# A change to a kernel

A Trainium2 kernel in Tile for eight cores. Each change is traced through the code before it is run; then its result is given, and at the end why.

## The inputs

From the reference program:

~~~python
kernel_name = 'mk_audio_tower_d1_tok_audfeat512_r4_ec619f'
~~~

The reference program's inputs, by name, type and shape, before any split over the cores:

~~~text
x: bfloat16 [32, 125, 64]
L0_tok_kernel: bfloat16 [9, 64, 128]
L0_tok_bias: bfloat16 [128]
L0_attn_Wk: bfloat16 [128, 128]
L0_attn_bk: bfloat16 [128]
L0_attn_Wv: bfloat16 [128, 128]
L0_attn_bv: bfloat16 [128]
L0_attn_Wq: bfloat16 [128, 128]
L0_attn_bq: bfloat16 [128]
L0_attn_Wo: bfloat16 [128, 128]
L0_attn_bo: bfloat16 [128]
L0_ffn_gate_w: bfloat16 [8, 128]
L0_ffn_base_w1: bfloat16 [8, 256, 128]
L0_ffn_spline_w1: bfloat16 [8, 256, 128, 8]
L0_ffn_scaler_w1: bfloat16 [8, 256, 128]
L0_ffn_base_w2: bfloat16 [8, 256, 128]
L0_ffn_spline_w2: bfloat16 [8, 256, 128, 8]
L0_ffn_scaler_w2: bfloat16 [8, 256, 128]
L0_ffn_base_w3: bfloat16 [8, 128, 256]
L0_ffn_spline_w3: bfloat16 [8, 128, 256, 8]
L0_ffn_scaler_w3: bfloat16 [8, 128, 256]
~~~

## The kernel

This version passes the check below.

~~~python
import contextlib
import numpy as np
import concourse.bass as bass
import concourse.tile as tile
from concourse import mybir
from concourse.kernels.custom_comms.mesh import tile_mesh_allgather_device
AF = mybir.ActivationFunctionType
OP = mybir.AluOpType
BF = mybir.dt.bfloat16
FH = mybir.dt.float16
F32 = mybir.dt.float32
I32 = mybir.dt.int32
U32 = mybir.dt.uint32
SH = ("core_a", "core_b", "hbm")
ALL = [list(range(8))]
T = 117
NB = 4
NT = T * NB
E = 8
P = 128
GR = ((0, 64), (64, 96), (96, 112), (112, 120), (120, 128))
def input_shard_spec():
    spec = {"x": (SH, None, None)}
    for w in ("1", "2", "3"):
        spec["L0_ffn_base_w" + w] = (SH, None, None)
        spec["L0_ffn_scaler_w" + w] = (SH, None, None)
        spec["L0_ffn_spline_w" + w] = (SH, None, None, None)
    return spec
def kernel(tc, ins, outs):
    nc = tc.nc
    out = outs[0]
    ctx = contextlib.ExitStack()
    with ctx:
        cst = ctx.enter_context(tc.sbuf_pool(name="cst", bufs=1))
        mw = ctx.enter_context(tc.sbuf_pool(name="mw", bufs=1))
        wstk = contextlib.ExitStack()
        ctx_c = contextlib.ExitStack()
        raw = wstk.enter_context(tc.sbuf_pool(name="raw", bufs=1))
        dp = ctx.enter_context(tc.tile_pool(name="dp", bufs=1, space=bass.MemoryType.DRAM))
        ps = ctx.enter_context(tc.psum_pool(name="ps", bufs=6))
        V = nc.vector
        A = nc.scalar
        G = nc.gpsimd
        PE = nc.tensor
        def psum(shape, dt=F32):
            return ps.tile(shape, dt, tag="ps", name="ps")
        ii = np.arange(T)
        dd = ii[None, :] - ii[:, None]
        mask_np = np.where(dd > 0, 0.1 * np.power(0.9, np.maximum(dd - 1, 0)), 0.0).astype(np.float32)
        cen_np = np.arange(10) - 4.5
        cols = [
            np.eye(P),
            np.pad(mask_np, ((0, P - T), (0, 0))),
            np.tile(np.arange(8)[None, :], (P, 1)),
            np.tile(cen_np[None, :], (P, 1)),
            np.tile(-cen_np[None, :], (P, 1)),
            np.zeros((P, 0)),
            np.zeros((P, 0)),
            np.tile(((7 - np.arange(8)) / 16.0)[None, :], (P, 1)),
            np.tile(np.repeat([lo + 1 for lo, _ in GR], E)[None, :], (P, 1)),
            np.tile(np.repeat([hi - lo for lo, hi in GR], E)[None, :], (P, 1)),
            np.tile(np.array([1e9, 1e9] + [hi - lo + 0.5 for lo, hi in GR] + [0.5])[None, :], (P, 1)),
        ]
        offs = np.cumsum([0] + [c.shape[1] for c in cols])
        ctab = nc.inline_tensor(np.ascontiguousarray(np.concatenate(cols, axis=1).astype(np.float32)))
        cp = cst.tile([P, int(offs[-1])], F32, name="cp")
        itab = nc.inline_tensor(np.concatenate([np.eye(P), np.tile(np.arange(1, 129)[None, :], (P, 1)),
                                                np.pad((dd > 0).astype(np.float32), ((0, P - T), (0, 0)))], axis=1).astype(mybir.dt.np(BF)))
        cb = cst.tile([P, 2 * P + T], BF, name="cb")
        A.dma_start(cb[:], itab[:, :])
        ident = cb[:, 0:P]
        iota1 = cb[:, P:2 * P]
        tri = cb[:T, 2 * P:]
        dw = np.arange(125)[:, None] - np.arange(T)[None, :]
        btab = nc.inline_tensor(((dw >= 0) & (dw < 9)).astype(np.float32))
        band = raw.tile([125, T], F32, name="band")
        def cc(i, p=P):
            return cp[:p, int(offs[i]):int(offs[i + 1])]
        identf = cc(0)
        dmask = cc(1, T)
        iota8 = cc(2)
        cen = cc(3)
        ncen = cc(4)
        ones = cst.tile([P, P], BF, name="ones")
        V.memset(ones[:], 1.0)
        warm = cst.tile([1, 1], F32, name="warm")
        A.activation(warm[:], ones[0:1, 0:1], AF.Silu)
        xd = [raw.tile([125, 2, 128], BF, name="xd%d" % i) for i in range(2)]
        for i in range(2):
            V.memset(xd[i][96:125, :, 64:128], 0.0)
            nc.sync.dma_start(xd[i][:, :, 0:64], ins["x"][2 * i:2 * i + 2].rearrange("b t c -> t b c"))
            A.dma_start(xd[i][0:124, :, 64:128], ins["x"][2 * i:2 * i + 2, 1:125, :].rearrange("b t c -> t b c"))
        kern = raw.tile([P, 4, 128], BF, name="kern")
        kern8 = raw.tile([64, 128], BF, name="kern8")
        kr = ins["L0_tok_kernel"]
        raw1 = raw.tile([P, 2, P, 8], BF, name="raw1")
        raw2 = raw.tile([P, 2, P, 8], BF, name="raw2")
        raw3 = raw.tile([P, 2, P, 8], BF, name="raw3")
        bs = [raw.tile([P, 2, P], BF, name="bs%d" % i) for i in range(3)]
        sc = [raw.tile([P, 2, P], BF, name="sc%d" % i) for i in range(3)]
        def small_w(eng, dst, nm, w, hf):
            src = ins["L0_ffn_%s_w%d" % (nm, w)][0]
            if w < 3:
                eng.dma_start(dst[:, hf], src[P * hf:P * hf + P])
            else:
                eng.dma_start(dst[:], src.rearrange("o (fh i) -> o fh i", i=P))
        S = nc.sync
        A.dma_start(kern8[:], kr[8])
        A.dma_start(band[:], btab[:, :])
        S.dma_start(kern[:], kr[0:8].rearrange("(j two) c f -> (two c) j f", two=2))
        for hf in range(2):
            sl = slice(P * hf, P * hf + P)
            small_w(S, sc[0], "scaler", 1, hf)
            S.dma_start(raw1[:, hf], ins["L0_ffn_spline_w1"][0, sl])
            small_w(S, sc[1], "scaler", 2, hf)
            S.dma_start(raw2[:, hf], ins["L0_ffn_spline_w2"][0, sl])
            small_w(S, bs[0], "base", 1, hf)
            small_w(S, bs[1], "base", 2, hf)
        S.dma_start(cp[:], ctab[:, :])
        small_w(S, sc[2], "scaler", 3, 0)
        small_w(S, bs[2], "base", 3, 0)
        S.dma_start(raw3[:], ins["L0_ffn_spline_w3"][0].rearrange("o (fh i) c -> o fh i c", i=P))
        tokb = raw.tile([T, 128], BF, name="tokb")
        bob = raw.tile([T, 128], BF, name="bob")
        wq_ = raw.tile([P, P], BF, name="wq_")
        wk_ = raw.tile([P, P], BF, name="wk_")
        wv_ = raw.tile([P, P], BF, name="wv_")
        wo_ = raw.tile([P, P], BF, name="wo_")
        bcol = raw.tile([P, 3], BF, name="bcol")
        gw = raw.tile([E, P], BF, name="gw")
        G.dma_start(tokb[:], ins["L0_tok_bias"][:].partition_broadcast(T))
        G.dma_start(bob[:], ins["L0_attn_bo"][:].partition_broadcast(T))
        G.dma_start(wk_[:], ins["L0_attn_Wk"][:, :])
        G.dma_start(wq_[:], ins["L0_attn_Wq"][:, :])
        G.dma_start(wv_[:], ins["L0_attn_Wv"][:, :])
        G.dma_start(wo_[:], ins["L0_attn_Wo"][:, :])
        for j, n in enumerate(("bk", "bq", "bv")):
            G.dma_start(bcol[:, j:j + 1], ins["L0_attn_" + n][:].unsqueeze(1))
        G.dma_start(gw[:], ins["L0_ffn_gate_w"][:, :])
        def small(n, shape, dt=F32):
            return cst.tile(shape, dt, name=n)
        HB = range(2)
        xT, pcs = [], []
        xsq = raw.tile([125, NB, 64], F32, name="xsq")
        xss = small("xss", [125, NB])
        for i in HB:
            sl = slice(2 * i, 2 * i + 2)
            V.tensor_tensor(xsq[:, sl], xd[i][:, :, 0:64], xd[i][:, :, 0:64], op=OP.mult)
            V.tensor_reduce(xss[:, sl], xsq[:, sl], axis=mybir.AxisListType.X, op=OP.add)
        for i in HB:
            pt = psum([P, 2, P], BF)
            for b in range(2):
                PE.transpose(pt[:, b, 0:125], xd[i][:, b], ident[:125, :125])
            xt_ = raw.tile([P, 2, 125], BF, name="xT%d" % i)
            V.tensor_copy(xt_[:], pt[:, :, 0:125])
            xT.append(xt_)
        wE = [cst.tile([P, E, 2, 9, P], BF, name="wE%d" % i) for i in range(2)]
        w3E = [cst.tile([P, E, 9, P], BF, name="w3E%d" % i) for i in range(2)]
        mW = [mw.tile([P, 2, 9, P], BF, name="mW%d" % i, tag="m%d" % i) for i in range(2)]
        mW3 = [mw.tile([P, 9, P], BF, name="mW3%d" % i, tag="n%d" % i) for i in range(2)]
        scT = [raw.tile([P, 2, P], BF, name="scT%d" % i) for i in range(3)]
        def prep_sc(w, js):
            n = len(js)
            pt = psum([P, 2, P], BF)
            for k, j in enumerate(js):
                PE.transpose(pt[:, k], sc[w][:, j], ident[:])
            A.copy(scT[w][:, js[0]:js[0] + n], pt[:, 0:n])
        def prep_bs(w, js):
            pt = psum([P, 2, P], BF)
            for k, j in enumerate(js):
                PE.transpose(pt[:, k], bs[w][:, j], ident[:])
            for k, j in enumerate(js):
                dst = mW[j][:, w, 8] if w < 2 else mW3[j][:, 8]
                A.copy(dst, pt[:, k])
        def prep_spline(w, j):
            src = (raw1, raw2, raw3)[w]
            pt = psum([P, 8, P], BF)
            for c in range(8):
                PE.transpose(pt[:, c], src[:, j, :, c], ident[:])
            dst = mW[j][:, w, 0:8] if w < 2 else mW3[j][:, 0:8]
            V.tensor_tensor(dst, pt[:], scT[w][:, j:j + 1].broadcast_to([P, 8, P]), op=OP.mult)
        cx = ctx_c.enter_context(tc.collective(replica_groups=ALL, shared_outs=[wE[0][:], wE[1][:], w3E[0][:], w3E[1][:]], sems=4))
        PAT = "R p w s o -> S p R w s o"
        pw = psum([T, NB])
        PE.matmul(pw[:], band[:], xss[:], start=True, stop=True)
        prep_sc(0, (0,))
        prep_spline(0, 0)
        prep_sc(1, (0,))
        prep_spline(1, 0)
        prep_bs(0, (0,))
        prep_bs(1, (0,))
        cx.remote_dma_broadcast_einops(wE[0][:], mW[0][:], remote_sem=cx.sems[0], repeat=PAT)
        for i in HB:
            pc = psum([T, 2, P])
            for b in range(2):
                for j in range(4):
                    PE.matmul(pc[:, b], xT[i][:, b, 2 * j:2 * j + T], kern[:, j], start=(j == 0), stop=False)
                PE.matmul(pc[:, b], xT[i][0:64, b, 8:8 + T], kern8[:], start=False, stop=True)
            pcs.append(pc)
        def rsqrt(y, x, tmp):
            V.tensor_scalar(y.bitcast(I32), x.bitcast(I32), -0.5, float(0x5f3759df), op0=OP.mult, op1=OP.add)
            for _ in range(2):
                V.tensor_tensor(tmp, y, y, op=OP.mult)
                V.scalar_tensor_tensor(tmp, tmp, -0.5, x, op0=OP.mult, op1=OP.mult)
                V.scalar_tensor_tensor(y, tmp, 1.5, y, op0=OP.add, op1=OP.mult)
        wr = small("wr", [T, NB])
        wsq = small("wsq", [T, NB])
        wt = small("wt", [T, NB])
        V.tensor_scalar(wsq[:], pw[:], 1e-30, None, op0=OP.max)
        rsqrt(wr[:], wsq[:], wt[:])
        V.scalar_tensor_tensor(wt[:], wr[:], -1e-7, wr[:], op0=OP.mult, op1=OP.mult)
        V.tensor_tensor(wr[:], wr[:], wt[:], op=OP.add)
        V.tensor_scalar(wr[:], wr[:], 1.0, 1.0 / (1.0 + 1e-7), op0=OP.min, op1=OP.mult)
        h, hbo, th1 = [], [], []
        for i in HB:
            t_ = raw.tile([T, 2, P], F32, name="th1_%d" % i)
            for b in range(2):
                A.activation(t_[:, b], pcs[i][:, b], AF.Tanh, scale=wr[:, 2 * i + b:2 * i + b + 1])
            th1.append(t_)
        for i in HB:
            h_ = raw.tile([T, 2, P], F32, name="h%d" % i)
            V.tensor_tensor(h_[:], th1[i][:], tokb[:].unsqueeze(1).broadcast_to([T, 2, P]), op=OP.add)
            V.tensor_scalar(h_[:], h_[:], 0.0, None, op0=OP.max)
            h.append(h_)
        def layernorm(dsts, srcs, n):
            mvs, rss = [], []
            for i in HB:
                st = small("st%s%d" % (n, i), [T, 2, 6])
                mv = small("mv%s%d" % (n, i), [T, 2, 2])
                rs = small("rs%s%d" % (n, i), [T, 2])
                for b in range(2):
                    V.bn_stats(st[:, b], srcs[i][:, b])
                for b in range(2):
                    V.bn_aggr(mv[:, b], st[:, b])
                ve = small("ve%s%d" % (n, i), [T, 2])
                tm = small("tm%s%d" % (n, i), [T, 2])
                V.tensor_scalar(ve[:], mv[:, :, 1], 1e-5, None, op0=OP.add)
                rsqrt(rs[:], ve[:], tm[:])
                mvs.append(mv)
                rss.append(rs)
            for i in HB:
                for b in range(2):
                    V.tensor_scalar(dsts[i][:, b], srcs[i][:, b], mvs[i][:, b, 0:1], rss[i][:, b:b + 1],
                                    op0=OP.subtract, op1=OP.mult)
        xn = [raw.tile([T, 2, P], BF, name="xn%d" % i) for i in HB]
        layernorm(xn, h, "1")
        for i in HB:
            hb_ = raw.tile([T, 2, P], F32, name="hbo%d" % i)
            G.tensor_tensor(hb_[:], h[i][:], bob[:].unsqueeze(1).broadcast_to([T, 2, P]), op=OP.add)
            hbo.append(hb_)
        prep_sc(0, (1,))
        prep_spline(0, 1)
        prep_sc(1, (1,))
        prep_spline(1, 1)
        prep_bs(0, (1,))
        prep_bs(1, (1,))
        cx.remote_dma_broadcast_einops(wE[1][:], mW[1][:], remote_sem=cx.sems[1], repeat=PAT)
        prep_sc(2, (0, 1))
        prep_bs(2, (0, 1))
        for j in range(2):
            prep_spline(2, j)
            cx.remote_dma_broadcast_einops(w3E[j][:], mW3[j][:], remote_sem=cx.sems[2 + j], repeat="R p s o -> S p R s o")
        for i, dst in enumerate((wE[0], wE[1], w3E[0], w3E[1])):
            cx.wait_inc(cx.sems[i], 16, acquire=[dst[:]])
        ctx_c.close()
        wvT = raw.tile([P, P], BF, name="wvT")
        wvo = raw.tile([P, P], BF, name="wvo")
        bvo = raw.tile([1, P], BF, name="bvo")
        gwT = raw.tile([P, E], F32, name="gwT")
        pt = psum([P, P], BF)
        PE.transpose(pt[:], wv_[:], ident[:])
        A.copy(wvT[:], pt[:])
        pt = psum([P, P])
        PE.matmul(pt[:], wvT[:], wo_[:], start=True, stop=True)
        A.copy(wvo[:], pt[:])
        pt = psum([1, P])
        PE.matmul(pt[:], bcol[:, 2:3], wo_[:], start=True, stop=True)
        A.copy(bvo[:], pt[:])
        pt = psum([P, E], BF)
        PE.transpose(pt[:], gw[:], ident[:E, :E])
        V.tensor_copy(gwT[:], pt[:])
        xnT, kT, qT, vo, sT = [], [], [], [], []
        for i in HB:
            pt = psum([P, 2, P], BF)
            for b in range(2):
                PE.transpose(pt[:, b, 0:T], xn[i][:, b], ident[:T, :T])
            t_ = raw.tile([P, 2, T], BF, name="xnT%d" % i)
            A.copy(t_[:], pt[:, :, 0:T])
            xnT.append(t_)
        for i in HB:
            pk = psum([P, 2, T])
            PE.matmul(pk[:], wk_[:], xnT[i][:], start=True, stop=True)
            pq = psum([P, 2, T])
            PE.matmul(pq[:], wq_[:], xnT[i][:], start=True, stop=True)
            k_ = raw.tile([P, 2, T], BF, name="kT%d" % i)
            q_ = raw.tile([P, 2, T], BF, name="qT%d" % i)
            A.activation(k_[:], pk[:], AF.Identity, bias=bcol[:, 0:1])
            V.tensor_scalar(q_[:], pq[:], bcol[:, 1:2], None, op0=OP.add)
            kT.append(k_)
            qT.append(q_)
        for i in HB:
            pS = psum([T, 2, T])
            for b in range(2):
                PE.matmul(pS[:, b], kT[i][:, b], qT[i][:, b], start=True, stop=True)
            s_ = raw.tile([T, 2, T], BF, name="sT%d" % i)
            V.tensor_tensor(s_[:], pS[:], dmask.unsqueeze(1).broadcast_to([T, 2, T]), op=OP.mult)
            sT.append(s_)
            pv = psum([T, 2, P])
            for b in range(2):
                PE.matmul(pv[:, b], xnT[i][:, b], wvo[:], start=True, stop=False)
                PE.matmul(pv[:, b], ones[0:1, 0:T], bvo[:], start=False, stop=True)
            v_ = raw.tile([T, 2, P], BF, name="vo%d" % i)
            A.copy(v_[:], pv[:])
            vo.append(v_)
        acc = raw.tile([T, NB, P], F32, name="acc")
        h2 = [acc[:, 2 * i:2 * i + 2] for i in HB]
        for i in HB:
            pa = psum([T, 2, P])
            for b in range(2):
                PE.matmul(pa[:, b], sT[i][:, b], vo[i][:, b], start=True, stop=True)
            V.tensor_tensor(h2[i], pa[:], hbo[i][:], op=OP.add)
        hd = dp.tile([NT, P], F32, name="hd")
        ghd = dp.tile([NT, 2], F32, name="ghd")
        nc.sync.dma_start(hd[:].rearrange("(b t) f -> t b f", b=NB), acc[:])
        acc2 = cst.tile([T, NB, P], F32, name="acc2")
        nc.sync.dma_start(acc2[:], hd[:].rearrange("(p j) f -> p j f", j=NB))
        ghp = cst.tile([T, NB, 2], F32, name="ghp")
        xt = [raw.tile([T, 2, P], F32, name="xt%d" % i) for i in HB]
        layernorm(xt, h2, "2")
        xtT = raw.tile([P, NB, T], F32, name="xtT")
        xv16 = cst.tile([P, NB, T], FH, name="xv16")
        xb = cst.tile([P, NB, T], BF, name="xb")
        lg = small("lg", [T, NB, E])
        for i in HB:
            sl = slice(2 * i, 2 * i + 2)
            pt = psum([P, 2, T])
            for b in range(2):
                PE.transpose(pt[:, b], xt[i][:, b], identf[:T, :T])
            A.activation(xv16[:, sl], pt[:], AF.Copy, scale=2.5)
            V.tensor_copy(xtT[:, sl], pt[:])
            A.activation(xb[:, sl], pt[:], AF.Silu)
        pg = psum([T, NB, E])
        for b in range(NB):
            PE.matmul(pg[:, b], xtT[:, b], gwT[:], start=True, stop=True)
        xtb = cst.tile([T, NB, P], BF, name="xtb")
        for i in HB:
            G.tensor_copy(xtb[:, 2 * i:2 * i + 2], xt[i][:])
        wstk.close()
        wk = ctx.enter_context(tc.sbuf_pool(name="wk", bufs=2, reuse_waits="tile"))
        xs = wk.tile([P, 8, NT], FH, name="xs", bufs=1)
        gfm = wk.tile([P, 5, 8, 2, 64], FH, name="gfm", bufs=1)
        gbm = wk.tile([P, 5, 2, 64], BF, name="gbm", bufs=1)
        lstk = contextlib.ExitStack()
        wl = lstk.enter_context(tc.sbuf_pool(name="wl", bufs=4, reuse_waits="tile"))
        ys = [ps.tile([T, NB, P], F32, tag="y%d" % k, name="y%d" % k, bufs=1) for k in range(2)]
        SQ6 = float(6.0 ** -0.5)
        SQ46 = float((4.0 / 6.0) ** 0.5)
        U16 = mybir.dt.uint16
        EPE = mybir.EngineType.PE
        EDV = mybir.EngineType.DVE
        RS = OP.subtract
        class Basis:
            def __init__(self, pool, v16, c0, nci, nact, n):
                self.v16, self.c0, self.nci, self.nact = v16, c0, nci, nact
                self.t, self.a, self.a2, self.s2 = [pool.tile([P, nci, n], FH, name=tg) for tg in ("bt", "ba", "ba2", "bs2")]
            def abs(self):
                absact(self.t, self.v16, self.c0, self.nact)
            def pre(self):
                absdve(self.t, self.v16, self.c0, self.nact, self.nci)
                V.tensor_scalar(self.a[:], self.t[:], 2.0, 2.0, op0=OP.min, op1=RS)
                V.tensor_scalar(self.t[:], self.t[:], 1.0, 1.0, op0=OP.min, op1=RS)
            def sq(self):
                A.activation(self.a2[:], self.a[:], AF.Square, scale=SQ6)
                A.activation(self.s2[:], self.t[:], AF.Square, scale=SQ46)
            def out(self, eng, dst):
                eng.tensor_tensor(dst, self.s2[:], self.a2[:], op=RS)
            def cube(self):
                V.tensor_tensor(self.a2[:], self.a2[:], self.a[:], op=OP.mult)
                V.tensor_tensor(self.s2[:], self.s2[:], self.t[:], op=OP.mult)
        def absact(t, v16, c0, nact):
            for c in range(nact):
                A.activation(t[:, c], v16, AF.Abs, bias=ncen[:, c0 + c:c0 + c + 1])
        def absdve(t, v16, c0, nact, nci):
            for c in range(nact, nci):
                V.tensor_scalar(t[:, c], v16, cen[:, c0 + c:c0 + c + 1], None, op0=RS)
            if nact < nci:
                ti = t[:, nact:].bitcast(U16)
                V.tensor_scalar(ti, ti, 0x7fff, None, op0=OP.bitwise_and)
        cnt = small("cnt", [P, E])
        c8 = small("c8", [P, E])
        ci8 = small("ci8", [P, E], U32)
        top = small("top", [T, NB, E])
        tix = small("tix", [T, NB, E], U32)
        sel = small("sel", [T, NB, E], BF)
        idx = small("idx", [T, NB, 2])
        hif = small("hif", [P, E])
        gd = small("gd", [T, NB, 1])
        nn = small("nn", [T, NB, 2])
        oh = small("oh", [T, NB, 2, E])
        ohs = small("ohs", [T, NB, E], BF)
        csp = small("csp", [T, NB, E], BF)
        eq5 = small("eq5", [P, 5, E])
        tb5 = small("tb5", [P, 5, E])
        base_e = small("base_e", [P, E])
        size_e = small("size_e", [P, E])
        posw = small("posw", [T, NB, E])
        val = small("val", [T, NB, E])
        poh = small("poh", [T, NB, 2, E])
        slot = small("slot", [T, NB, 2])
        ovf = small("ovf", [1, E], I32)
        ovn = small("ovn", [1, 1], I32)
        gh = small("gh", [T, NB, 2])
        gu = small("gu", [T, NB, 2])
        hreg = []
        prp = []
        i8b = cc(2, T).unsqueeze(1).broadcast_to([T, NB, E])
        def bE(x):
            return x[:T].unsqueeze(1).broadcast_to([T, NB, E])
        def gate_top():
            V.tensor_copy(lg[:], pg[:])
            for b in range(NB):
                V.max(top[:, b], lg[:, b])
            V.tensor_tensor(sel[:], lg[:], top[:, :, 1:2].broadcast_to([T, NB, E]), op=OP.is_ge)
        def gate_count():
            pcn = psum([P, E])
            for b in range(NB):
                PE.matmul(pcn[:], ones[:T, :], sel[:, b], start=(b == 0), stop=(b == NB - 1))
            return pcn
        def gate_rank(pcn):
            V.tensor_tensor(cnt[:], pcn[:], cc(7), op=OP.add)
            V.max(c8[:], cnt[:])
            V.max_index(ci8[:], c8[:], cnt[:])
            for k in range(2):
                hreg.append(nc.values_load(ci8[0:1, k:k + 1], engines=[EPE, EDV], min_val=0, max_val=7))
        def fillers():
            for b in range(NB):
                yield V.max_index(tix[:, b], top[:, b], lg[:, b])
            V.tensor_tensor(gd[:], top[:, :, 1:2], top[:, :, 0:1], op=RS)
            A.activation(gd[:], gd[:], AF.Tanh, scale=0.5)
            yield V.tensor_copy(idx[:], tix[:, :, 0:2])
            yield V.tensor_copy(hif[:], ci8[:])
            yield V.tensor_tensor(oh[:], cc(2, T).unsqueeze(1).unsqueeze(1).broadcast_to([T, NB, 2, E]),
                                  idx[:].unsqueeze(3).broadcast_to([T, NB, 2, E]), op=OP.is_equal)
            yield V.tensor_scalar(nn[:, :, 0:1], gd[:], -0.5, 0.5, op0=OP.mult, op1=OP.add)
            yield V.tensor_scalar(nn[:, :, 1:2], gd[:], 0.5, 0.5, op0=OP.mult, op1=OP.add)
            yield V.tensor_tensor(ohs[:], oh[:, :, 0], oh[:, :, 1], op=OP.add)
            yield V.tensor_tensor(eq5[:], hif[:, 2:7].unsqueeze(2).broadcast_to([P, 5, E]),
                                  iota8.unsqueeze(1).broadcast_to([P, 5, E]), op=OP.is_equal)
            for b in range(1, NB):
                yield V.tensor_tensor(csp[:, b], csp[:, b - 1], ohs[:, b - 1], op=OP.add)
            pr = psum([T, NB, E])
            PE.matmul(pr[:], tri[:], ohs[:], start=True, stop=False)
            PE.matmul(pr[:], ones[:T, :T], csp[:], start=False, stop=True)
            yield V.tensor_tensor(tb5[:], eq5[:], cc(8).rearrange("p (r e) -> p r e", e=E), op=OP.mult)
            yield V.tensor_reduce(base_e[:], tb5[:].rearrange("p r e -> p e r"), axis=mybir.AxisListType.X, op=OP.add)
            yield V.tensor_tensor(tb5[:], eq5[:], cc(9).rearrange("p (r e) -> p r e", e=E), op=OP.mult)
            yield V.tensor_reduce(size_e[:], tb5[:].rearrange("p r e -> p e r"), axis=mybir.AxisListType.X, op=OP.add)
            yield V.tensor_copy(posw[:], pr[:])
            for k in range(2):
                yield V.scalar_tensor_tensor(gu[:, :, k], idx[:, :, 0], hif[:T, k:k + 1], nn[:, :, 0], op0=OP.is_equal, op1=OP.mult)
                yield V.scalar_tensor_tensor(gh[:, :, k], idx[:, :, 1], hif[:T, k:k + 1], nn[:, :, 1], op0=OP.is_equal, op1=OP.mult)
            yield V.tensor_tensor(val[:], posw[:], bE(base_e), op=OP.add)
            yield V.tensor_tensor(posw[:], posw[:], bE(size_e), op=OP.is_lt)
            yield V.scalar_tensor_tensor(gh[:], gh[:], -1.0, gu[:], op0=OP.mult, op1=RS)
            yield V.tensor_tensor(val[:], val[:], posw[:], op=OP.mult)
            yield V.tensor_tensor(ovf[:], c8[0:1], cc(10, 1), op=OP.is_gt)
            yield V.tensor_tensor(poh[:], oh[:], val[:].unsqueeze(2).broadcast_to([T, NB, 2, E]), op=OP.mult)
            yield V.tensor_reduce(ovn[:], ovf[:], axis=mybir.AxisListType.X, op=OP.max)
            yield V.tensor_reduce(slot[:], poh[:], axis=mybir.AxisListType.X, op=OP.add)
        fl = fillers()
        def fill(n):
            for _ in range(n):
                next(fl, None)
        xbf = xb[:].rearrange("p b t -> p (b t)")
        xvf = xv16[:].rearrange("p b t -> p (b t)")
        def l1mm(pps, tasks, s, first, last):
            for ti, (reg, ob) in enumerate(tasks):
                for w in range(2):
                    PE.matmul(pps[ti][w][:], wE[ob][:, bass.ds(reg, 1), w, s, :].rearrange("p a o -> p (a o)"),
                              xs[:, s] if s < 8 else xbf, start=first, stop=last)
        def l1ev(pp, ob, i):
            hv = mw.tile([P, NT], F32, name="hv", tag="n%d" % i)
            hv16 = wk.tile([P, NT], FH, name="hv16")
            t1 = wk.tile([P, NT], F32, name="t1", bufs=1)
            A.activation(t1[:], pp[0][:], AF.Copy, scale=2.5)
            V.tensor_tensor(hv[:], t1[:], pp[1][:], op=OP.mult)
            V.tensor_scalar(hv16[:], hv[:], -6.0, 6.0, op0=OP.max, op1=OP.min)
            return hv, hv16
        def w3prep(reg, fh, par):
            wp = mw.tile([P, 13, P], BF, name="wp", tag="m%d" % par)
            wt = wt_pool.tile([P, 10, P], FH, name="wt", bufs=1)
            wq = wt_pool.tile([P, 10, P], BF, name="wq", bufs=2)
            V.memset(wp[:, 0:2], 0.0)
            V.memset(wp[:, 10:12], 0.0)
            V.tensor_copy(wp[:, 2:10].unsqueeze(1), w3E[fh][:, bass.ds(reg, 1), 0:8])
            V.tensor_scalar(wp[:, 12:13], w3E[fh][:, bass.ds(reg, 1), 8], -1.0, None, op0=OP.mult)
            G.tensor_tensor(wt[:], wp[:, 0:10], wp[:, 2:12], op=OP.add)
            G.tensor_tensor(wt[:], wt[:], wp[:, 1:11], op=RS)
            G.tensor_tensor(wq[:], wt[:], wp[:, 1:11], op=RS)
            return wp, wq
        def every4(f, j):
            return f.rearrange("p (t j) -> p j t", j=NB)[:, j]
        class L3:
            def __init__(self, y, hvs, ws, nacts, first, last):
                self.y, self.hvs, self.first, self.last = y, hvs, first, last
                self.wp, self.wq = ws
                self.s, self.q = [None, None], [None, None]
                self.nacts = nacts
            def silu(self):
                self.hb = wk.tile([P, NT], BF, name="hb")
                A.activation(self.hb[:], self.hvs[0][:], AF.Silu, scale=0.4)
            def abs(self, g):
                self.s[g] = wt_pool.tile([P, 5, NT], FH, name="ts", bufs=3)
                self.q[g] = wt_pool.tile([P, 5, NT], FH, name="tq", bufs=3)
                absact(self.s[g], self.hvs[1][:], 5 * g, self.nacts[g])
            def pre(self, g):
                s_ = self.s[g]
                absdve(s_, self.hvs[1][:], 5 * g, self.nacts[g], 5)
                V.tensor_scalar(s_[:], s_[:], 1.0, 1.0, op0=OP.min, op1=RS)
            def sq(self, g):
                A.activation(self.q[g][:], self.s[g][:], AF.Square, scale=SQ6)
            def cube(self, g):
                V.tensor_tensor(self.q[g][:], self.q[g][:], self.s[g][:], op=OP.mult)
            def mm(self, lhs, w, first, fin):
                for b in range(NB):
                    PE.matmul(self.y[:, b], every4(lhs, b), w, start=(first and b == 0), stop=(fin and b == NB - 1))
            def mm0(self):
                self.mm(self.hb[:], self.wp[:, 12], self.first, False)
            def tents(self, g):
                for c in range(5):
                    ci = 5 * g + c
                    if 1 <= ci <= 8:
                        self.mm(self.s[g][:, c], self.wp[:, 1 + ci], False, False)
            def cubes(self, g):
                fin = self.last and g == 1
                for b in range(NB):
                    for c in range(5):
                        PE.matmul(self.y[:, b], every4(self.q[g][:, c], b), self.wq[:, 5 * g + c], start=False,
                                  stop=(fin and b == NB - 1 and c == 4))
        def addy(y, g, dst=None):
            for b in range(NB):
                V.scalar_tensor_tensor((dst or acc2)[:, b], y[:, b], g(b), acc2[:, b], op0=OP.mult, op1=OP.add)
        SETS = [0, 1, 1, 1, 1]
        def cold_zero():
            G.memset(gbm[:, 1:].rearrange("p g h w -> p (g h w)").bitcast(F32), 0.0)
            for gi in range(1, 5):
                G.memset(gfm[:, gi].rearrange("p s h w -> p (s h w)").bitcast(F32), 0.0)
        def cold_gates():
            for k, g_ in enumerate((Gs, Gb)):
                for b in range(NB):
                    V.tensor_scalar(g_[:, b], iota1[:T], slot[:, b, k:k + 1], nn[:, b, k:k + 1], op0=OP.is_equal, op1=OP.mult)
            V.tensor_tensor(Gs[:], Gs[:], Gb[:], op=OP.add)
            V.tensor_scalar(Gb[:], Gs[:], 0.0, None, op0=OP.is_gt)
        def cold_gather():
            px = psum([P, P])
            for b in range(NB):
                PE.matmul(px[:], xtb[:, b], Gb[:, b], start=(b == 0), stop=(b == NB - 1))
            A.activation(gx16[:], px[:], AF.Copy, scale=2.5)
            for gi, (lo, hi) in enumerate(GR):
                o = 64 * SETS[gi]
                A.activation(gbm[:, gi, 0, lo - o:hi - o], px[:, lo:hi], AF.Silu)
            ppt = psum([64, 2, NB, P], BF)
            for st_ in range(2):
                for b in range(NB):
                    PE.transpose(ppt[:, st_, b, 0:T], Gs[:, b, 64 * st_:64 * st_ + 64], ident[:T, :T])
            A.copy(PT[:], ppt[:, :, :, 0:T])
        def cold_write(f, half):
            for gi, (lo, hi) in enumerate(GR):
                o = 64 * SETS[gi]
                V.tensor_tensor(gfm[:, gi, :, half, lo - o:hi - o], f.s2[:, :, lo:hi], f.a2[:, :, lo:hi], op=RS)
        def cold_l1(ob):
            p1 = psum([64, 2, 2, P])
            for gi in range(5):
                for s in (8, 0, 1, 2, 3, 4, 5, 6, 7):
                    PE.matmul(p1[:, SETS[gi]], gfm[:, gi, s, 0, :] if s < 8 else gbm[:, gi, 0, :],
                              wE[ob][:, bass.ds(cregs[gi], 1), :, s, :].rearrange("p a w o -> p (a w) o"),
                              start=(gi == 0 and s == 8), stop=(gi == 4 and s == 7))
            return p1
        def cold_ev(p1, ob):
            t1 = wk.tile([64, 2, P], F32, name="ct1", tag="t1", bufs=1)
            A.activation(t1[:], p1[:, :, 0], AF.Copy, scale=2.5)
            V.tensor_tensor(hg[:, :, ob], t1[:], p1[:, :, 1], op=OP.mult)
        def cold_mid():
            pT = psum([P, 2, 2, 64])
            for ob in range(2):
                for st_ in range(2):
                    PE.transpose(pT[:, ob, st_], hg[:, st_, ob], identf[:64, :64])
            V.tensor_scalar(chv16[:].rearrange("p a (s w) -> p a s w", s=2), pT[:], -6.0, 6.0, op0=OP.max, op1=OP.min)
            for gi, (lo, hi) in enumerate(GR):
                o = 64 * SETS[gi]
                A.activation(gbm[:, gi, :, lo - o:hi - o], pT[:, :, SETS[gi], lo - o:hi - o], AF.Silu, scale=0.4)
        def cold_l3():
            p3 = psum([64, 2, P])
            for gi in range(5):
                for fh in range(2):
                    for s in (8, 0, 1, 2, 3, 4, 5, 6, 7):
                        PE.matmul(p3[:, SETS[gi]], gfm[:, gi, s, fh, :] if s < 8 else gbm[:, gi, fh, :],
                                  w3E[fh][:, bass.ds(cregs[gi], 1), s, :].rearrange("p a o -> p (a o)"),
                                  start=(gi == 0 and fh == 0 and s == 8), stop=(gi == 4 and fh == 1 and s == 7))
            yc = wk.tile([64, 2, P], BF, name="yc", bufs=1)
            A.copy(yc[:], p3[:])
            p5 = psum([T, NB, P])
            for b in range(NB):
                for st_ in range(2):
                    PE.matmul(p5[:, b], every4(PT[:, st_].rearrange("s b t -> s (b t)"), b), yc[:, st_], start=(st_ == 0), stop=(st_ == 1))
            return p5
        def basis(g):
            return Basis(wl, xvf, 1 + 2 * g, 2, (2, 1, 1, 1)[g], NT)
        def bout(f, g, eng):
            f.out(eng, xs[:, 2 * g:2 * g + 2])
        V.memset(csp[:, 0], 0.0)
        f0, f1 = basis(0), basis(1)
        f0.abs()
        f1.abs()
        gate_top()
        pcn = gate_count()
        f0.pre()
        f0.sq()
        gate_rank(pcn)
        T01 = [(hreg[0], 0), (hreg[1], 0)]
        pps = [[psum([P, NT]) for _ in range(2)] for _ in range(2)]
        l1mm(pps, T01, 8, True, False)
        f2 = basis(2)
        f2.abs()
        f1.pre()
        f1.sq()
        f0.cube()
        bout(f0, 0, G)
        f3 = basis(3)
        f3.abs()
        fill(4)
        f2.pre()
        f2.sq()
        f1.cube()
        bout(f1, 1, G)
        l1mm(pps, T01, 0, False, False)
        l1mm(pps, T01, 1, False, False)
        f3.pre()
        f3.sq()
        f2.cube()
        bout(f2, 2, V)
        l1mm(pps, T01, 2, False, False)
        l1mm(pps, T01, 3, False, False)
        f3.cube()
        bout(f3, 3, V)
        l1mm(pps, T01, 4, False, False)
        l1mm(pps, T01, 5, False, False)
        l1mm(pps, T01, 6, False, False)
        l1mm(pps, T01, 7, False, True)
        lstk.close()
        wt_pool = ctx.enter_context(tc.sbuf_pool(name="wt", bufs=1, reuse_waits="tile"))
        Gs = wt_pool.tile([T, NB, P], BF, name="Gs")
        Gb = wt_pool.tile([T, NB, P], BF, name="Gb")
        PT = wt_pool.tile([64, 2, NB, T], BF, name="PT")
        gx16 = wt_pool.tile([P, P], FH, name="gx16")
        hg = wt_pool.tile([64, 2, 2, P], F32, name="hg")
        chv16 = wt_pool.tile([P, 2, P], FH, name="chv16")
        def l1all(k):
            pp = [[psum([P, NT]) for _ in range(2)]]
            for si, s_ in enumerate((8, 0, 1, 2, 3, 4, 5, 6, 7)):
                l1mm(pp, [(hreg[k], 1)], s_, si == 0, si == 8)
            return pp[0]
        cold_zero()
        hv0 = l1ev(pps[0], 0, 0)
        hv1 = l1ev(pps[1], 0, 1)
        pp2 = l1all(0)
        pp3 = l1all(1)
        fill(99)
        nc.sync.dma_start(ghd[:].rearrange("(b t) k -> t b k", b=NB), gh[:])
        nc.sync.dma_start(ghp[:], ghd[:].rearrange("(p j) k -> p j k", j=NB))
        NA = (3, 3)
        t0 = L3(ys[0], hv0, w3prep(hreg[0], 0, 0), NA, True, False)
        t0.abs(0)
        cold_gates()
        t0.silu()
        cold_gather()
        t0.pre(0)
        t0.sq(0)
        cf = Basis(wt_pool, gx16[:], 1, 8, 4, P)
        cf.abs()
        cf.pre()
        cf.sq()
        t0.abs(1)
        t0.cube(0)
        cf.cube()
        cold_write(cf, 0)
        t0.mm0()
        t0.tents(0)
        cregs = [nc.values_load(ci8[0:1, k:k + 1], engines=[EPE], min_val=0, max_val=7) for k in range(2, 7)]
        t0.pre(1)
        t0.sq(1)
        c1 = cold_l1(0)
        t0.cube(1)
        t0.tents(1)
        t1_ = L3(ys[1], hv1, w3prep(hreg[1], 0, 1), NA, True, False)
        t1_.abs(0)
        t1_.silu()
        t0.cubes(0)
        t1_.pre(0)
        t1_.sq(0)
        cold_ev(c1, 0)
        c1 = cold_l1(1)
        t0.cubes(1)
        t1_.abs(1)
        t1_.cube(0)
        t1_.mm0()
        t1_.tents(0)
        t1_.pre(1)
        t1_.sq(1)
        hv2 = l1ev(pp2, 1, 0)
        cold_ev(c1, 1)
        cold_mid()
        cg = Basis(wt_pool, chv16[:, 0], 1, 8, 4, P)
        cg.abs()
        t1_.cube(1)
        cg.pre()
        cg.sq()
        t1_.tents(1)
        t1_.cubes(0)
        t1_.cubes(1)
        cg.cube()
        cold_write(cg, 0)
        cg = Basis(wt_pool, chv16[:, 1], 1, 8, 4, P)
        cg.abs()
        cg.pre()
        cg.sq()
        t2 = L3(ys[0], hv2, w3prep(hreg[0], 1, 0), NA, False, True)
        t2.abs(0)
        t2.silu()
        t2.pre(0)
        t2.sq(0)
        cg.cube()
        cold_write(cg, 1)
        t2.abs(1)
        t2.cube(0)
        t2.mm0()
        t2.tents(0)
        p5 = cold_l3()
        t2.cubes(0)
        t2.pre(1)
        t2.sq(1)
        hv3 = l1ev(pp3, 1, 1)
        t3 = L3(ys[1], hv3, w3prep(hreg[1], 1, 1), NA, False, True)
        t3.silu()
        t3.abs(0)
        t2.cube(1)
        t2.tents(1)
        t2.cubes(1)
        t3.pre(0)
        t3.sq(0)
        t3.abs(1)
        V.tensor_tensor(acc2[:], acc2[:], p5[:], op=OP.add)
        t3.cube(0)
        t3.mm0()
        t3.tents(0)
        t3.cubes(0)
        t3.pre(1)
        t3.sq(1)
        addy(ys[0], lambda b: ghp[:, b, 0:1])
        t3.cube(1)
        t3.tents(1)
        t3.cubes(1)
        res = cst.tile([T, NB, P], BF, name="res")
        addy(ys[1], lambda b: ghp[:, b, 1:2], res)
        allr = wE[0][:T].rearrange("p e w s o -> p (e w s o)")[:, 0:E * NB * P].rearrange("p (r b f) -> p r b f", r=E, b=NB)
        fin = ctx.enter_context(tc.collective(replica_groups=ALL, shared_outs=[allr], sems=1))
        ova = nc.values_load(ovn[0:1, 0:1], min_val=0, max_val=1)
        with tc.If(ova > 0):
            og = small("og", [T, NB, 2])
            ogr = small("ogr", [T, NB])
            ogt = small("ogt", [T, NB])
            er = small("er", [P, 1])
            ogp = small("ogp", [T, NB])
            addy(ys[1], lambda b: ghp[:, b, 1:2])
            V.tensor_tensor(poh[:], oh[:], posw[:].unsqueeze(2).broadcast_to([T, NB, 2, E]), op=OP.mult)
            V.tensor_reduce(og[:], poh[:], axis=mybir.AxisListType.X, op=OP.add)
            V.tensor_scalar(og[:], og[:], -1.0, 1.0, op0=OP.mult, op1=OP.add)
            V.tensor_tensor(og[:], og[:], nn[:], op=OP.mult)
            with tc.For_i(2, 8) as it:
                fr = nc.values_load(ovf[0:1, bass.ds(it, 1)], min_val=0, max_val=1)
                with tc.If(fr > 0):
                    reg = nc.values_load(ci8[0:1, bass.ds(it, 1)], engines=[EPE, EDV], min_val=0, max_val=7)
                    V.tensor_copy(er[:], hif[:, bass.ds(it, 1)])
                    V.scalar_tensor_tensor(ogr[:], idx[:, :, 0], er[:T, 0:1], og[:, :, 0], op0=OP.is_equal, op1=OP.mult)
                    V.scalar_tensor_tensor(ogt[:], idx[:, :, 1], er[:T, 0:1], og[:, :, 1], op0=OP.is_equal, op1=OP.mult)
                    V.scalar_tensor_tensor(ogr[:], ogr[:], -1.0, ogt[:], op0=OP.mult, op1=RS)
                    for ob in range(2):
                        pp = [[psum([P, NT]) for _ in range(2)]]
                        for si, s_ in enumerate((8, 0, 1, 2, 3, 4, 5, 6, 7)):
                            l1mm(pp, [(reg, ob)], s_, si == 0, si == 8)
                        tt = L3(ys[0], l1ev(pp[0], ob, ob), w3prep(reg, ob, ob), (2, 2), ob == 0, ob == 1)
                        tt.silu()
                        tt.mm0()
                        for g in range(2):
                            tt.abs(g)
                            tt.pre(g)
                            tt.sq(g)
                            tt.tents(g)
                            tt.cube(g)
                            tt.cubes(g)
                    nc.sync.dma_start(ghd[:, 0:1].rearrange("(b t) k -> t (b k)", b=NB), ogr[:])
                    nc.sync.dma_start(ogp[:], ghd[:, 0:1].rearrange("(p j) k -> p (j k)", j=NB))
                    addy(ys[0], lambda b: ogp[:, b:b + 1])
            V.tensor_copy(res[:], acc2[:])
        fin.remote_dma_broadcast_einops(allr, res[:], remote_sem=fin.sems[0], repeat="R p b f -> S p R b f")
        fin.wait_inc(fin.sems[0], 16, acquire=[allr])
        nc.sync.dma_start(out[:, :, :].rearrange("b t f -> (b t) f").rearrange("(r p j) f -> p r j f", r=E, j=NB), allr)
~~~

## The check

Each version is built for the chip and then run in the instruction-level simulator with its race detector on. The run must end, and the outputs must be finite and agree with the reference within bounds. A version can fail by a data race, a semaphore race, a deadlock, NaN or inf, wrong values, a read of memory that it has not written, or a refusal by the build. The simulator fills memory that was never written with NaN and refuses most reads of bytes that still belong to an earlier tile. Tile gives a tile its slot at its first write; tiles of one tag take their slots in the order in which the code first writes them, while other ready work may be reordered; a deadlock over slots is found when the kernel is built.

## Change 1, to the kernel above

~~~diff
--- before.py
+++ after.py
@@ -312,7 +312,7 @@
             v_ = raw.tile([T, 2, P], BF, name="vo%d" % i)
             A.copy(v_[:], pv[:])
             vo.append(v_)
-        acc = raw.tile([T, NB, P], F32, name="acc")
+        acc = cst.tile([T, NB, P], F32, name="acc")
         h2 = [acc[:, 2 * i:2 * i + 2] for i in HB]
         for i in HB:
             pa = psum([T, 2, P])
@@ -322,8 +322,6 @@
         hd = dp.tile([NT, P], F32, name="hd")
         ghd = dp.tile([NT, 2], F32, name="ghd")
         nc.sync.dma_start(hd[:].rearrange("(b t) f -> t b f", b=NB), acc[:])
-        acc2 = cst.tile([T, NB, P], F32, name="acc2")
-        nc.sync.dma_start(acc2[:], hd[:].rearrange("(p j) f -> p j f", j=NB))
         ghp = cst.tile([T, NB, 2], F32, name="ghp")
         xt = [raw.tile([T, 2, P], F32, name="xt%d" % i) for i in HB]
         layernorm(xt, h2, "2")
@@ -347,7 +345,7 @@
             G.tensor_copy(xtb[:, 2 * i:2 * i + 2], xt[i][:])
         wstk.close()
         wk = ctx.enter_context(tc.sbuf_pool(name="wk", bufs=2, reuse_waits="tile"))
-        xs = wk.tile([P, 8, NT], FH, name="xs", bufs=1)
+        xs = wk.tile([P, 8, NT], FH, name="xs", tag="xs", bufs=1)
         gfm = wk.tile([P, 5, 8, 2, 64], FH, name="gfm", bufs=1)
         gbm = wk.tile([P, 5, 2, 64], BF, name="gbm", bufs=1)
         lstk = contextlib.ExitStack()
@@ -483,7 +481,8 @@
             hv16 = wk.tile([P, NT], FH, name="hv16")
             t1 = wk.tile([P, NT], F32, name="t1", bufs=1)
             A.activation(t1[:], pp[0][:], AF.Copy, scale=2.5)
-            V.tensor_tensor(hv[:], t1[:], pp[1][:], op=OP.mult)
+            V.tensor_tensor(hv[:].rearrange("p (j t) -> p j t", j=NB), t1[:].rearrange("p (t j) -> p j t", j=NB),
+                            pp[1][:].rearrange("p (t j) -> p j t", j=NB), op=OP.mult)
             V.tensor_scalar(hv16[:], hv[:], -6.0, 6.0, op0=OP.max, op1=OP.min)
             return hv, hv16
         def w3prep(reg, fh, par):
@@ -523,7 +522,7 @@
                 V.tensor_tensor(self.q[g][:], self.q[g][:], self.s[g][:], op=OP.mult)
             def mm(self, lhs, w, first, fin):
                 for b in range(NB):
-                    PE.matmul(self.y[:, b], every4(lhs, b), w, start=(first and b == 0), stop=(fin and b == NB - 1))
+                    PE.matmul(self.y[:, b], lhs[:, b * T:b * T + T], w, start=(first and b == 0), stop=(fin and b == NB - 1))
             def mm0(self):
                 self.mm(self.hb[:], self.wp[:, 12], self.first, False)
             def tents(self, g):
@@ -535,7 +534,7 @@
                 fin = self.last and g == 1
                 for b in range(NB):
                     for c in range(5):
-                        PE.matmul(self.y[:, b], every4(self.q[g][:, c], b), self.wq[:, 5 * g + c], start=False,
+                        PE.matmul(self.y[:, b], self.q[g][:, c, b * T:b * T + T], self.wq[:, 5 * g + c], start=False,
                                   stop=(fin and b == NB - 1 and c == 4))
         def addy(y, g, dst=None):
             for b in range(NB):
@@ -666,6 +665,8 @@
         pp2 = l1all(0)
         pp3 = l1all(1)
         fill(99)
+        acc2 = wk.tile([T, NB, P], F32, name="acc2", tag="xs", bufs=1)
+        nc.sync.dma_start(acc2[:], hd[:].rearrange("(p j) f -> p j f", j=NB))
         nc.sync.dma_start(ghd[:].rearrange("(b t) k -> t b k", b=NB), gh[:])
         nc.sync.dma_start(ghp[:], ghd[:].rearrange("(p j) k -> p j k", j=NB))
         NA = (3, 3)
~~~

### Trace

1. The hunks in order.
 a. `acc` moves from pool `raw` to pool `cst`: same shape [117, 4, 128] F32, 2048 bytes per partition.
 b. The early `acc2` (`cst`, 2048 bytes) and its load from `hd` are removed.
 c. `xs` in `wk` gets an explicit `tag="xs"`, bufs=1.
 d. `l1ev` writes `hv` through a (j t) view, reading `t1` and `pp[1]` through (t j) views.
 e. `mm` takes `lhs[:, b * T:b * T + T]` in place of `every4(lhs, b)`.
 f. `cubes` makes the same substitution on `self.q[g][:, c]`.
 g. After `fill(99)`, a new `acc2` is made in `wk` under tag `xs`, bufs=1, followed by the load from `hd`.

2. Hunk a. `h2 = [acc[:, 2 * i:2 * i + 2] for i in HB]` writes all four b rows through the two `V.tensor_tensor(h2[i], pa[:], hbo[i][:], op=OP.add)` calls. The readers are the store to `hd` and `layernorm(xt, h2, "2")`. Space: `cst` gains 2048 bytes for `acc` and loses 2048 for `acc2`; `raw` shrinks by 2048. Growth is zero, so no sum is needed. Living longer than `raw` harms nothing here.

3. Hunk b. Which code read `acc2` between the old and the new place? The basis work, gates, `l1mm` and `l1all` use `xs`, `xb`, `xv16`, `pg` and the small tiles; none uses `acc2`. `addy` names `acc2` in its body, but is defined as a closure and first called after `t3.sq(1)`, by which time the name is bound. The first reader is `V.tensor_tensor(acc2[:], acc2[:], p5[:], op=OP.add)`, after the new load in program order. `hd` is written by the earlier store, and Tile tracks that dependence through the DRAM tile. No unwritten read here.

4. Hunk d, by index. Token n = 4t + j is at `t1[n]`. The (t j) view with j=4 gives element (j, t) = flat 4t + j; t runs 0..116, so the last is 4*116 + 3 = 467 = NT - 1. The output view (j t) puts it at flat j*117 + t: (0,0) goes to 0, (1,0) to 117, (3,116) to 467. Both views are [128, 4, 117], and the `pp[1]` view is the same shape. Only `pp[1]` is in PSUM, so VectorE has one PSUM tensor input, which the Trainium skill's PSUM page allows; the reads are 4-byte and element aligned. Partition remains dim 0. The result goes to SBUF in F32. `hv16` is then an elementwise clamp with the same layout.

5. Hunks e and f. Is every `lhs` given to these calls in the new order? `hb` comes from `self.hvs[0]` = `hv`; `s` and `q` come from `self.hvs[1]` = `hv16`, elementwise. For b = 0 the slice is 0:117, for b = 1 it is 117:234, for b = 3 it is 351:468. Old `every4` at b took tokens 4t + b; the new slice at b holds those same tokens. The y rows are unchanged in meaning. `every4` is still used in `cold_l3` on `PT`, which is not permuted, so that use stays right. The overflow branch goes through the same `l1ev` and `L3`, so it is consistent too. Values close.

6. Hunks c and g: size of the shared slot. `xs` is 8 * 468 * 2 = 7488 bytes per partition, `acc2` is 2048. The slot takes the maximum, 7488, so space does not grow. With bufs=1 there is one slot for two tiles, so `acc2` can have it only after `xs` is released.

7. When is `xs` released? A release depends on every accessor of the tile. Accessors of `xs`: the `bout` writes for g = 0..3; `l1mm(pps, T01, 0..7, ...)`; `pp2 = l1all(0)` and `pp3 = l1all(1)`. All of these precede the new load. If these were the last, `acc2` would simply wait for the matmuls of `pp3` with s = 7, and nothing before them needs `acc2`.

8. Is there a later accessor? `l1mm` contains `xs[:, s] if s < 8 else xbf`. A further call is in the overflow branch, under `with tc.If(ova > 0):`, in `For_i(2, 8)` and `tc.If(fr > 0)`:
 `l1mm(pp, [(reg, ob)], s_, si == 0, si == 8)` with s_ over (8, 0, ..., 7).
For si = 1..8 it reads `xs[:, 0]` to `xs[:, 7]`. This is traced code even when the branch is not taken at run time, since the condition is a register value. So the last accessor of `xs` lies near the end of the kernel, after `acc2` is first written.

9. Follow the two waits.
 - The first write of `acc2`, `nc.sync.dma_start(acc2[:], hd[:]...)`, needs the one `xs` slot, hence the release of `xs`.
 - The release of `xs` needs the matmuls inside the `If`.
 - The `If` is scheduled as a discrete unit. Inside it, `addy(ys[1], lambda b: ghp[:, b, 1:2])` reads and writes `acc2`, as does `addy(ys[0], lambda b: ogp[:, b:b + 1])`, and `V.tensor_copy(res[:], acc2[:])` reads it.
 - So the `If` needs `acc2`, which needs the slot, which needs the `If`.
Also `addy(ys[1], ..., res)` before the branch reads `acc2`. No reordering helps: even with every ready instruction issued, the load of `acc2` has no slot.

10. Could the second slot request be met another way? bufs=1 is explicit on both tiles and the tag string is the same; pool `wk` has one slot for it. `reuse_waits="tile"` concerns what a reuse waits on; the printed code does not show it dropping accessors. Were the slot handed over early, the branch's `xs[:, s]` reads would touch bytes owned by `acc2`, which is a read of another tile's data, but the release rule makes the cycle come first.

11. Other tiles made again in the branch, such as `hv16`, `t1`, `hb`, `wt`, `ts` and `hv`, are new tiles made by `l1ev`, `L3` and `w3prep`, not old tiles read late, so they raise no similar cycle. `xb` and `wE` remain in `cst`. `allr` over `wE[0]` is unchanged.

12. Weighing. The permutation and pool move hold. The tag sharing puts `acc2` in the slot of a tile still read in the overflow branch, and that branch itself needs `acc2`. This is a certain cycle over a single slot, independent of input, found when the kernel is built. The less likely alternative is a refused stale read of `xs`. The forecast is deadlock.

Verdict before the run: it deadlocks (chance of passing: 4 in 100).

### Result

The version deadlocked.

~~~text
concourse.bass_interp.DeadlockException: Deadlock detected!
Tile acc2_815 (needed by I-816, InstDMACopy from kernel.py::669) is waiting for a slot of tag 'xs' of pool 'wk' (bufs=1); all of that tag's slots are held by xs_547.
If the tiles on a line above must be live at the same time, raise bufs= for their tag or give some of them another tag.
Core 0, ins I-1552, InstTensorTensor from kernel.py::753 deadlocked waiting for instruction I-816, InstDMACopy from kernel.py::669 to complete in instruction I-1552
Core 0, ins I-1599, InstTensorScalarPtr from kernel.py::541 deadlocked waiting for instruction I-1552, InstTensorTensor from kernel.py::753 to complete in instruction I-1599
Core 0, ins I-1600, InstTensorScalarPtr from kernel.py::541 deadlocked waiting for instruction I-1552, InstTensorTensor from kernel.py::753 to complete in instruction I-1600
Core 0, ins I-1600, InstTensorScalarPtr from kernel.py::541 deadlocked waiting for instruction I-1599, InstTensorScalarPtr from kernel.py::541 to start in instruction I-1600
Core 0, ins I-1601, InstTensorScalarPtr from kernel.py::541 deadlocked waiting for instruction I-1599, InstTensorScalarPtr from kernel.py::541 to start in instruction I-1601
Core 0, ins I-1602, InstTensorScalarPtr fro
~~~

## Trying a fix

Steps 8 and 9 found it: I-816, the load at line 669, lacks the one `xs` slot that xs_547 holds for the branch's `l1mm`; I-1552 and `addy` wait behind it. `acc2` needs a slot with no late reader: `acc`'s, equal in size, needing no extra space.

~~~diff
--- before.py
+++ after.py
@@ -313,5 +313,5 @@
             A.copy(v_[:], pv[:])
             vo.append(v_)
-        acc = cst.tile([T, NB, P], F32, name="acc")
+        acc = cst.tile([T, NB, P], F32, name="acc", tag="acc", bufs=1)
         h2 = [acc[:, 2 * i:2 * i + 2] for i in HB]
         for i in HB:
@@ -666,5 +666,5 @@
         pp3 = l1all(1)
         fill(99)
-        acc2 = wk.tile([T, NB, P], F32, name="acc2", tag="xs", bufs=1)
+        acc2 = cst.tile([T, NB, P], F32, name="acc2", tag="acc", bufs=1)
         nc.sync.dma_start(acc2[:], hd[:].rearrange("(p j) f -> p j f", j=NB))
         nc.sync.dma_start(ghd[:].rearrange("(b t) k -> t b k", b=NB), gh[:])
~~~

The last accessors of `acc` are the store to `hd` and `layernorm(xt, h2, "2")`; neither needs `acc2`, so the slot comes free and the cycle is gone. Both tiles take 2048 bytes, so `cst` does not grow, while a separate tag would add 2048 to a nearly full SBUF. `xs` keeps its slot for the branch. The remaining risk is a fault in the permuted `hv` path that the deadlock hid; its indices close in steps 4 and 5. Chance of passing: 91 in 100.

The patched version passed the check.

The run confirms that two tiles on tag `acc` in `cst` build, end and give values within bounds; the patched version was not run on a chip. The patch cures the fault: the load waits only for uses of `acc` that need no `acc2`. It gives up the sharing with `xs`. The forecast's "nearly full SBUF" rests on no printed sum and was not tested. The two tag lines were tested only together.

## Why change 1 failed

Tile frees a slot when every traced accessor of its tile is done, and an accessor inside a `tc.If` counts whether or not the branch is taken. The rule is that of Tile's releases, and the run bears it out. Before the change `xs` had its slot to itself and `acc2` had its own in `cst`, so a late read in the overflow branch held up no other tile. After the change the load of `acc2` waits for that branch's reads of `xs`, and the branch, which is scheduled as one unit, needs `acc2`.

On a chip. The build stops while the instructions are being ordered, so no program exists and nothing reaches a chip.

The trace in hindsight. The deciding steps are 8 and 9, and they hold. Step 10 left the effect of `reuse_waits="tile"` unread, and step 12 kept a stale read after an early handover open as the less likely outcome; the result settles it, since the slot was not handed over. The permutation of hunks d, e and f, traced in steps 4 and 5, is carried by the patched version too, which leaves those lines alone and passes.

To carry over. When a new tile is given the tag of an older one and must wait for its slot, as with `bufs=1`, find every traced access of the older tile, including those in a rarely taken `tc.If` reached through a helper such as `l1mm`, and check that none depends, directly or through other instructions, on the new tile's first write. A `tc.If` counts here as one unit with everything inside it. An access that only stands later in the code, and depends on nothing that waits for the new tile, may still be scheduled earlier.
